# A change to a kernel

A Trainium2 kernel in raw Bass. Each change is traced through the code before it is run; then its result is given, and at the end why.

## The inputs

From the reference program:

~~~python
kernel_name = 'mk_adaln_ffn_d1_seqx_r4_7bb747'
~~~

The reference program's inputs, by name, type and shape:

~~~text
x: float32 [32, 64, 1024]
itok_B_8_3872: int32 [32]
L0_cond_log_dt: float32 [64]
L0_cond_C: float32 [64, 64, 2]
L0_cond_log_A_real: float32 [64, 64]
L0_cond_A_imag: float32 [64, 64]
L0_cond_D: float32 [64]
L0_ffn_gate_w: float32 [16, 1024]
L0_ffn_u: float32 [1792, 1024]
L0_ffn_g: float32 [1792, 1024]
L0_ffn_d: float32 [1024, 1792]
~~~

## The kernel

This version passes the check below. Parts that the changes do not touch are left out, as marked.

~~~python
import math
from contextlib import ExitStack
import concourse.bass as bass
from concourse import mybir
B, H, L = 32, 64, 1024
N = 64
P = 128
E, INTER, K = 16, 112, 2
TOK = B * H
C = L // P
HG = P // B
G = H // HG
LO = 32
SEG = 3 * LO
KROW = L + P
MT = -(-K * TOK // P) + E - 1
LEAST = K * TOK // P
LOG2E = 1.0 / math.log(2.0)
LN2_HI = 0.693359375
LN2_LO = math.log(2.0) - LN2_HI
TWO_PI = 2.0 * math.pi
TWO_PI_HI = 6.28125
TWO_PI_MID = round((TWO_PI - TWO_PI_HI) * 2**20) / 2**20
TWO_PI_LO = TWO_PI - TWO_PI_HI - TWO_PI_MID
ROUND = 1.5 * 2.0**23
PI_IN = 3.1415925
EXP_TERMS = 7
GU = 2 * INTER
IG = P + E
IGS = 512 // IG
MC = MT + 1
WB = 4
PIECES = ((0, 4), (4, 8), (8, 16), (16, 24), (24, K * G))
NONE = 4 * K * TOK
HALF_DOWN = (P - 1) / (2.0 * P)
def build(nc, x_time, x_rows, lengths, params, skip, gate_t, gu_t, d_t, out):
    fp32, i32, u32 = mybir.dt.float32, mybir.dt.int32, mybir.dt.uint32
    ALU, ACT, AX = mybir.AluOpType, mybir.ActivationFunctionType, mybir.AxisListType
    ctx = ExitStack()
    with ctx:
        def sb(name, shape, dt=fp32):
            return ctx.enter_context(nc.sbuf_tensor(name, shape, dt))
        def pb(name, shape, dt=fp32):
            return ctx.enter_context(nc.psum_tensor(name, shape, dt))
        def sem(name):
            return ctx.enter_context(nc.semaphore(name))
        k_rows = nc.dram_tensor("k_rows", [H, KROW], fp32)
        y_rows = nc.dram_tensor("y_rows", [TOK, L], fp32).ap()
        flat = sb("arena", [P, 2 * HG * L + H * 2 * LO + 2 * HG * C * B + 2 * C * P])
        toep = flat[:, 0:2 * HG * L].rearrange("p (s h l) -> p s h l", s=2, h=HG)
        at = 2 * HG * L
        mag = flat[:, at:at + H * 2 * LO].rearrange("p (h l) -> p h l", h=H)
        at += H * 2 * LO
        u_t = flat[:, at:at + 2 * HG * C * B].rearrange("p (s h n) -> p s h n", s=2, h=HG)
        at += 2 * HG * C * B
        y_t = flat[:, at:at + 2 * C * P].rearrange("p (s c n) -> p s c n", s=2, c=C)
        slot_row = flat[:, 0:K * G * P].rearrange("p (j r) -> p j r", j=K * G)
        slot_hot = flat[:, K * G * (P + 2 * MC):K * G * (P + 3 * MC)].rearrange("p (j n) -> p j n", j=K * G)
        slot_tile = flat[:, K * G * P:K * G * (P + 2 * MC)].rearrange("p (j n) -> p j n", j=K * G)
        par = sb("par", [P, 5, H])
        LOGDT, LOGA, AIM, CRE, CIM = range(5)
        skip_row = sb("skip_row", [1, H])
# ... lines 63 to 74 left out
        wave = sb("wave", [P, 2, HG, SEG])
        am = sb("am", [P, 2, HG, LO])
        am2 = sb("am2", [P, 2, HG, LO])
        bm = sb("bm", [P, 2, HG, LO])
        k_sb = sb("k_sb", [LO, 2, HG, LO])
        zero = sb("zero", [H, P])
        y_tok = sb("y_tok", [P, 2, C, IG])
        mask_t = sb("mask_t", [P, C, B])
        len_i = sb("len_i", [P, B], i32)
        len_f = sb("len_f", [P, B])
        time_col = sb("time_col", [P, C])
        ident = sb("ident", [P, P])
        ident_gate = sb("ident_gate", [P, C, IG])
        logits = sb("logits", [P, G, E])
        top_v = sb("top_v", [P, G, 8])
        top_i = sb("top_i", [P, G, 8], u32)
        iota_row = sb("iota_row", [P, P])
        not_before = sb("not_before", [P, P])
        ones = sb("ones", [P, P])
# ... lines 94 to 101 left out
        both = sb("both", [P, E, G])
# ... lines 103 to 129 left out
        od = sb("od", [P, 2, L])
        conv_ps = pb("conv_ps", [P, HG, 512])
        k_bank = pb("k_bank", [P, HG, LO])
        k_ps = k_bank[0:LO, :, :]
        later_ps = conv_ps[:, 0, 0:E * G].rearrange("p (e g) -> p e g", e=E)
        count_ps = conv_ps[:, 1, 0:E * G].rearrange("p (e g) -> p e g", e=E)
        table_ps = conv_ps[:, 2, 0:2 * MC]
        down_ps = conv_ps[:, 0:2, :]
        gu_ps = conv_ps[:, 2, 0:GU]
        hid_ps = conv_ps[0:INTER, 3, 0:P]
        turn_ps = pb("turn_ps", [P, -(-C // IGS), 512])
        ytr_ps = turn_ps[:, 0:2, :].rearrange("p b n -> p (b n)")
        par_in = sem("par_in")
        len_in = sem("len_in")
        gate_in = sem("gate_in")
        ys_cleared = sem("ys_cleared")
        x_copied = sem("x_copied")
# ... lines 147 to 171 left out
        toep_in = [sem(f"toep_in{i}") for i in range(2)]
        toep_first = [[sem(f"toep_first{p}_{h}") for h in range(HG)] for p in range(2)]
        u_in = [sem(f"u_in{i}") for i in range(2)]
        conv_done = sem("conv_done")
        conv_read = sem("conv_read")
        log_made = sem("log_made")
        post_done = sem("post_done")
        ytr_read = sem("ytr_read")
        top_made = sem("top_made")
        y_stored = [sem(f"y_stored{i}") for i in range(2)]
        starts_marked = sem("starts_marked")
        ident_copied = sem("ident_copied")
        top_found = sem("top_found")
        spread_made = sem("spread_made")
        spread_exp = sem("spread_exp")
        chosen_made = sem("chosen_made")
        counted = sem("counted")
        hot_made = sem("hot_made")
# ... lines 190 to 214 left out
        def tiles_in_use(eng):
            return eng.value_load(ends_i[0:1, E - 1:E], min_val=LEAST, max_val=MT)
        def pairs(eng, used, pair):
            pair(1)
            with eng.Fori(1, (LEAST - 1) // 4 + 1) as i:
                pair(2 * i)
                pair(2 * i + 1)
            with eng.Fori((LEAST - 1) // 2 + 1, (MT - 3) // 2) as i:
                with eng.If(used >= 2 * i + 1):
                    pair(i)
        def first_step(s):
            return min(s - (s + 1) % 2, MT - 2)
        def hs(g):
            return bass.ds(g * HG, HG)
        @block.sync
        def _(sp):
            sp.dma_start(par[:, :, :], params).then_inc(par_in, 16)
            sp.dma_start(skip_row[:, :], skip).then_inc(par_in, 16)
            sp.dma_start(len_i[:, :], lengths.partition_broadcast(P)).then_inc(len_in, 16)
            sp.dma_start(ident_gate[:, :, P:], gate_t).then_inc(gate_in, 16)
            def copy_x(q):
                part = slice(q * (TOK // 8), (q + 1) * (TOK // 8))
                sp.dma_start(out[part, :], x_rows[part, :]).then_inc(x_copied, 16)
            sp.wait_ge(ys_cleared, 1)
            sp.dma_start(out[TOK:, :], ys[:, 0, :]).then_inc(spare_out, 16)
            sp.wait_ge(zero_made, 1)
            sp.dma_start(k_rows.ap()[:, 0:P - 1], zero[:, 0:P - 1]).then_inc(pads_out, 16)
            for q in range(6):
                copy_x(q)
            sp.wait_ge(pads_out, 16)
            def load_expert(e):
                s = e % WB
                sp.dma_start(w_gu[:, s * C * GU:(s + 1) * C * GU], gu_t[e]).then_inc(w_in[s], 16)
                sp.dma_start(w_d[:, s * L:(s + 1) * L], d_t[e]).then_inc(w_in[s], 16)
            for g in range(G):
                p, i = g % 2, g // 2
                sp.wait_ge(k_added, g + 1)
                sp.dma_start(bass.AP(k_rows, g * HG * KROW + P - 1, [[LO, LO], [KROW, HG], [1, LO]]),
                             k_sb[:, p, :, :]).then_inc(k_stored[p], 16)
                if g >= 2:
                    sp.wait_ge(conv_done, (g - 1) * HG)
                sp.dma_start(u_t[:, p, :, :], x_time[:, g * HG:(g + 1) * HG, :]).then_inc(u_in[p], 16)
                sp.wait_ge(k_stored[p], 16 * (i + 1))
                if g < 2:
                    for h in range(HG):
# ... lines 260 to 268 left out
            for e in range(WB):
                sp.wait_ge(w_in[e % WB], 32)
                sp.sem_inc(weights_ready, 1)
            sp.wait_ge(ends_made, 1)
            sp.wait_ge(lists_made, 1)
            for e in range(WB, E):
                end = sp.value_load(ends_i[0:1, e - WB:e - WB + 1], min_val=1, max_val=MT)
                sp.wait_ge(down_done, end)
                load_expert(e)
                sp.wait_ge(w_in[e % WB], 32 * (e // WB + 1))
                sp.sem_inc(weights_ready, 1)
        @block.gpsimd
        def _(pool):
            made = [0]
            def link(ins):
                made[0] += 1
                ins.then_inc(pool_chain, 1)
                pool.wait_ge(pool_chain, made[0])
            nc.gpsimd.memset(zero[:, :], 0.0).then_inc(zero_made, 1)
            for k, m in ((0, LO), (1, LO), (2, 1)):
                nc.gpsimd.iota(steps[:, k * LO:(k + 1) * LO], [[m, LO]], base=0, channel_multiplier=0,
# ... lines 290 to 296 left out
            nc.gpsimd.iota(spare[:, :], [[0, 1]], base=TOK + 1, channel_multiplier=1,
                           allow_small_or_imprecise_dtypes=True)
            nc.gpsimd.memset(ys[:, :, :], 0.0).then_inc(ys_cleared, 1)
            nc.gpsimd.memset(ones[:, :], 1.0)
            link(nc.gpsimd.memset(not_before[:, :], 0.0))
# ... lines 302 to 307 left out
            def growth(lo, hi):
                nc.gpsimd.tensor_tensor(mag[:, lo:hi, :],
                                        decay[:, lo:hi].unsqueeze(2).to_broadcast([P, hi - lo, 2 * LO]),
                                        steps[:, LO:].unsqueeze(1).to_broadcast([P, hi - lo, 2 * LO]),
                                        ALU.mult).then_inc(growth_made, 1)
            def phases(g, p, first):
                if not first:
                    pool.wait_ge(angle_made, g - 1)
                nc.gpsimd.tensor_tensor(phase[:, p, :, :],
                                        omega[:, hs(g)].unsqueeze(2).to_broadcast([P, HG, SEG]),
                                        steps[:, :].unsqueeze(1).to_broadcast([P, HG, SEG]),
                                        ALU.mult).then_inc(phase_made, 1)
            def factors(g, p, first):
                pool.wait_ge(wave_made, g + 1)
                if not first:
                    pool.wait_ge(k_made, g - 1)
                bc = [P, HG, LO]
                nc.gpsimd.tensor_tensor(am[:, p, :, :], wave[:, p, :, 0:LO],
                                        cs_re[:, hs(g)].unsqueeze(2).to_broadcast(bc), ALU.mult).then_inc(am_steps, 1)
                nc.gpsimd.tensor_tensor(am2[:, p, :, :], wave[:, p, :, LO:2 * LO],
                                        cs_im[:, hs(g)].unsqueeze(2).to_broadcast(bc), ALU.mult).then_inc(am_steps, 1)
                nc.gpsimd.tensor_tensor(bm[:, p, :, :], wave[:, p, :, 2 * LO:], mag[:, hs(g), LO:],
                                        ALU.mult).then_inc(am_steps, 1)
                pool.wait_ge(am_steps, 4 * g + 3)
                nc.gpsimd.tensor_tensor(am[:, p, :, :], am[:, p, :, :], am2[:, p, :, :], ALU.add).then_inc(am_steps, 1)
                pool.wait_ge(am_steps, 4 * g + 4)
                nc.gpsimd.tensor_tensor(am[:, p, :, :], am[:, p, :, :], mag[:, hs(g), 0:LO],
                                        ALU.mult).then_inc(factors_made, 1)
# ... lines 336 to 339 left out
            phases(1, 1, True)
            link(nc.gpsimd.tensor_tensor(tmp[:, 22, :], tmp[:, 5, :], tmp[:, 5, :], ALU.mult))
            link(nc.gpsimd.tensor_tensor(tmp[:, 23, :], par[:, AIM, :], par[:, AIM, :], ALU.mult))
            nc.gpsimd.tensor_tensor(tmp[:, 22, :], tmp[:, 22, :], tmp[:, 23, :], ALU.add).then_inc(square_made, 1)
            growth(2 * HG, H)
            pool.wait_ge(coef_made, 2)
            pool.wait_ge(mag_made, 1)
            for p in range(2):
                factors(p, p, True)
                phases(2 + p, p, False)
            nc.gpsimd.tensor_copy(ident_gate[:, :, 0:P], ident[:, :].unsqueeze(1).to_broadcast([P, C, P])
                                  ).then_inc(ident_copied, 1)
            link(nc.gpsimd.memset(not_first[:, :, :], 1.0))
            nc.gpsimd.memset(not_first[:, :, 0:1], 0.0).then_inc(starts_marked, 1)
            pool.wait_ge(mag_made, 2)
            with pool.Fori(1, G // 2 - 1) as i:
                for p in range(2):
                    factors(2 * i + p, p, False)
# ... lines 358 to 370 left out
            def gather(t):
                if t >= 2:
                    pool.wait_ge(turned, t - 1)
                nc.gpsimd.indirect_dma_start(
                    out=ys[:, t % 2, :], out_offset=None, in_=y_rows,
                    in_offset=bass.IndirectOffsetOnAxis(ap=from_row[:, t:t + 1], axis=0),
                    bounds_check=TOK - 1, oob_is_err=False).then_inc(gathered[t % 2], 16)
            def scatter(t):
                pool.wait_ge(od_act, t + 1)
                pool.wait_ge(od_dve, t + 1)
                if t >= 1:
                    pool.wait_ge(scattered[(t - 1) % 2], 16 * ((t - 1) // 2 + 1))
                nc.gpsimd.indirect_dma_start(
                    out=out, out_offset=bass.IndirectOffsetOnAxis(ap=to_row[:, t:t + 1], axis=0),
                    in_=od[:, t % 2, :], in_offset=None, compute_op=ALU.add,
                    bounds_check=TOK + P - 1, oob_is_err=True).then_inc(scattered[t % 2], 16)
            pool.wait_ge(sources_made, 1)
            for p in range(2):
                pool.wait_ge(y_stored[p], 16 * (G // 2))
            gather(0)
            gather(1)
            gather(2)
            pool.wait_ge(lists_made, 1)
            pool.wait_ge(x_copied, 8 * 16)
            pool.wait_ge(spare_out, 16)
# ... lines 396 to 415 left out
        def _(act):
            act.wait_ge(growth_made, 1)
            nc.scalar.activation(mag[:, 0:2 * HG, :], mag[:, 0:2 * HG, :], ACT.Exp).then_inc(mag_made, 1)
            act.wait_ge(trig_in, 1)
            nc.scalar.activation(tmp[:, 10, :], tmp[:, 9, :], ACT.Sin, scale=0.5)
            nc.scalar.activation(tmp[:, 11, :], tmp[:, 9, :], ACT.Sin).then_inc(half_sin, 1)
            def waves(g, p, first):
                act.wait_ge(angle_made, g + 1)
                if not first:
                    act.wait_ge(factors_made, g - 1)
                nc.scalar.activation(wave[:, p, :, :], angle[:, p, :, :], ACT.Sin).then_inc(wave_made, 1)
            def rows_out(g, p, i, first):
                act.wait_ge(post_done, g + 1)
                if not first:
                    act.wait_ge(y_stored[p], 16 * i)
                    act.wait_ge(log_made, g - 1)
                full = C // IGS
                nc.scalar.copy(y_tok[:, p, 0:full * IGS, :].rearrange("p (b c) n -> p b (c n)", c=IGS),
                               turn_ps[:, 0:full, 0:IGS * IG]).then_inc(ytr_read, 1)
                nc.scalar.copy(y_tok[:, p, full * IGS:, :],
                               turn_ps[:, full, 0:(C - full * IGS) * IG].rearrange("p (c n) -> p c n", n=IG)
                               ).then_inc(ytr_read, 1)
                act.wait_ge(ytr_read, 2 * g + 2)
                act.dma_start(y_rows[bass.ds(g * P, P), :].rearrange("t (c n) -> t c n", n=P), y_tok[:, p, :, 0:P]
                              ).then_inc(y_stored[p], 16)
            for g in range(2):
                waves(g, g % 2, True)
            act.wait_ge(growth_made, 2)
            nc.scalar.activation(mag[:, 2 * HG:, :], mag[:, 2 * HG:, :], ACT.Exp).then_inc(mag_made, 1)
            for g in range(2, 5):
                waves(g, g % 2, False)
            for p in range(2):
                rows_out(p, p, 0, True)
                waves(5 + p, 1 - p, False)
            with act.Fori(1, (G - 6) // 2) as i:
                for p in range(2):
                    rows_out(2 * i + p, p, i, False)
                    waves(2 * i + 5 + p, 1 - p, False)
            for g in range(G - 6, G):
                rows_out(g, g % 2, g // 2, False)
                if g + 5 < G:
                    waves(g + 5, (g + 5) % 2, False)
            act.wait_ge(spread_made, 2)
            nc.scalar.activation(spread[:, :, :], spread[:, :, :], ACT.Exp)
            nc.scalar.activation(top2[:, :, :], top2[:, :, :], ACT.Exp).then_inc(spread_exp, 1)
            nc.scalar.activation(silu[:, 0, 0:1], len_f[:, 0:1], ACT.Silu)
            def turn_half(t, p, first):
                act.wait_ge(turned, t + 1)
                if not first:
                    act.wait_ge(gu_done, t - 1)
                nc.scalar.copy(ys_t[:, p, 0:C // 2, :], ytr_ps[:, 0:L // 2].rearrange("p (c n) -> p c n", n=P)
                               ).then_inc(yst_act, 1)
            def gate(t, p, first):
                act.wait_ge(gu_done, t + 1)
                if not first:
                    act.wait_ge(hid_made, t - 1)
                nc.scalar.activation(silu[:, p, :], gu_ps[:, 0:INTER], ACT.Silu).then_inc(silu_made, 1)
            def weigh_half(t, p, i, first):
                act.wait_ge(down_done, t + 1)
                act.wait_ge(weight_copied, t + 1)
                if not first:
                    act.wait_ge(scattered[p], 16 * i)
                nc.scalar.mul(od[:, p, 0:L // 2], down_ps[:, 0, :], weight_now[:, p:p + 1]).then_inc(od_act, 1)
            turn_half(0, 0, True)
# ... lines 480 to 487 left out
            def pair(i):
                for p in (1, 0):
                    gate(2 * i + 2 - p, p, False)
                    turn_half(2 * i + 3 - p, 1 - p, False)
                    weigh_half(2 * i + 1 - p, 1 - p, i, False)
            act.wait_ge(ends_made, 1)
            used = tiles_in_use(act)
            pairs(act, used, pair)
# ... lines 496 to 503 left out
        def _(dve):
            vec = nc.vector
            made = [0]
            def link(ins):
                made[0] += 1
                ins.then_inc(chain, 1)
                dve.wait_ge(chain, made[0])
            def links(*instructions):
                for ins in instructions:
                    ins.then_inc(chain, 1)
                made[0] += len(instructions)
                dve.wait_ge(chain, made[0])
            def tt(out, a, b, op):
                link(nc.vector.tensor_tensor(out, a, b, op))
            def ts(out, a, s1, s2, op0, op1):
                link(nc.vector.tensor_scalar(out, a, s1, s2, op0, op1))
            def stt(out, a, s, b, op0, op1):
                link(nc.vector.scalar_tensor_tensor(out, a, s, b, op0, op1))
            def t(i, n=1):
                return tmp[:, i, :] if n == 1 else tmp[:, i:i + n, :]
# ... lines 524 to 551 left out
            def angles(g, p, first):
                dve.wait_ge(phase_made, g + 1)
                off_t = off_turns[:, :].unsqueeze(1).to_broadcast([P, HG, SEG])
                off_r = off_rad[:, :].unsqueeze(1).to_broadcast([P, HG, SEG])
                ph, tu, an = phase[:, p, :, :], turns[:, p, :, :], angle[:, p, :, :]
                nc.vector.scalar_tensor_tensor(tu, ph, 1.0 / TWO_PI, off_t, ALU.mult, ALU.add).then_inc(angle_steps, 1)
                dve.wait_ge(angle_steps, 6 * g + 1)
                nc.vector.tensor_scalar(tu, tu, ROUND, ROUND, ALU.add, ALU.subtract).then_inc(angle_steps, 1)
                dve.wait_ge(angle_steps, 6 * g + 2)
                if not first:
                    dve.wait_ge(wave_made, g - 1)
                nc.vector.scalar_tensor_tensor(an, tu, -TWO_PI_HI, ph, ALU.mult, ALU.add).then_inc(angle_steps, 1)
                dve.wait_ge(angle_steps, 6 * g + 3)
                nc.vector.scalar_tensor_tensor(an, tu, -TWO_PI_MID, an, ALU.mult, ALU.add).then_inc(angle_steps, 1)
                dve.wait_ge(angle_steps, 6 * g + 4)
                nc.vector.scalar_tensor_tensor(an, tu, -TWO_PI_LO, an, ALU.mult, ALU.add).then_inc(angle_steps, 1)
                dve.wait_ge(angle_steps, 6 * g + 5)
                nc.vector.tensor_tensor(an, an, off_r, ALU.add).then_inc(angle_steps, 1)
                dve.wait_ge(angle_steps, 6 * g + 6)
                nc.vector.tensor_scalar(an, an, PI_IN, -PI_IN, ALU.min, ALU.max).then_inc(angle_made, 1)
# ... lines 572 to 601 left out
            def kernel_rows(g, p, i, first):
                dve.wait_ge(k_made, g + 1)
                if not first:
                    dve.wait_ge(k_stored[p], 16 * i)
                nc.vector.tensor_copy(k_sb[:, p, :, :], k_ps[:, :, :]).then_inc(k_copied, 1)
                dve.wait_ge(k_copied, g + 1)
                nc.vector.tensor_tensor(k_sb[0:1, p, :, 0], k_sb[0:1, p, :, 0], skip_row[0:1, hs(g)],
                                        ALU.add).then_inc(k_added, 1)
            def outputs(g, p, first):
                if not first:
                    dve.wait_ge(post_done, g - 1)
                for h in range(HG):
                    dve.wait_ge(conv_done, g * HG + h + 1)
                    nc.vector.tensor_tensor(y_t[:, p, :, h * B:(h + 1) * B],
                                            conv_ps[:, h, 0:C * B].rearrange("p (c b) -> p c b", c=C),
                                            mask_t[:, :, :], ALU.mult).then_inc(conv_read, 1)
            def router(g, p):
                dve.wait_ge(ytr_read, 2 * g + 2)
                nc.vector.reduce_sum(logits[:, bass.ds(g, 1), :], y_tok[:, p, :, P:].rearrange("p c e -> p e c"),
                                     AX.X).then_inc(log_made, 1)
            def choose(lo, hi):
                for g in range(lo, hi):
                    nc.vector.max(top_v[:, g, :], logits[:, g, :]).then_inc(top_found, 1)
                dve.wait_ge(top_found, hi)
                for g in range(lo, hi):
                    nc.vector.max_index(top_i[:, g, :], top_v[:, g, :], logits[:, g, :]).then_inc(top_made, 1)
                dve.wait_ge(top_made, hi)
                n = hi - lo
                link(nc.vector.tensor_copy(expert[:, :, lo:hi], top_i[:, lo:hi, 0:K].rearrange("p g k -> p k g")))
                links(*[nc.vector.tensor_tensor(chosen[:, k, lo:hi, :],
                                                expert[:, k, lo:hi].unsqueeze(2).to_broadcast([P, n, E]),
                                                iota_row[:, 0:E].unsqueeze(1).to_broadcast([P, n, E]),
                                                ALU.is_equal) for k in range(K)])
                nc.vector.tensor_tensor(both[:, :, lo:hi].rearrange("p e g -> p g e"), chosen[:, 0, lo:hi, :],
                                        chosen[:, 1, lo:hi, :], ALU.add).then_inc(chosen_made, 1)
                tt(spread[:, lo:hi, :], logits[:, lo:hi, :], top_v[:, lo:hi, 0:1].to_broadcast([P, n, E]), ALU.subtract)
                nc.vector.tensor_tensor(top2[:, :, lo:hi], top_v[:, lo:hi, 0:K].rearrange("p g k -> p k g"),
                                        top_v[:, lo:hi, 0].unsqueeze(1).to_broadcast([P, K, n]),
                                        ALU.subtract).then_inc(spread_made, 1)
# ... lines 641 to 643 left out
            for c in range(C):
                last = nc.vector.tensor_scalar(mask_t[:, c, :], len_f[:, :], time_col[:, c:c + 1], None,
                                               ALU.is_gt, ALU.bypass)
            last.then_inc(mask_ready, 1)
            kernel_rows(0, 0, 0, True)
            angles(1, 1, True)
            angles(2, 0, False)
            kernel_rows(1, 1, 0, True)
            angles(3, 1, False)
            dve.wait_ge(mask_ready, 1)
            kernel_rows(2, 0, 1, False)
            outputs(0, 0, True)
            angles(4, 0, False)
            kernel_rows(3, 1, 1, False)
            outputs(1, 1, True)
            router(0, 0)
            angles(5, 1, False)
            with dve.Fori(1, (G - 4) // 2) as i:
                for p in range(2):
                    kernel_rows(2 * i + 2 + p, p, i + 1, False)
                    outputs(2 * i + p, p, False)
                    router(2 * i + p - 1, 1 - p)
                    angles(2 * i + 4 + p, p, False)
            for g in range(G - 4, G):
                if g + 2 < G:
                    kernel_rows(g + 2, g % 2, (g + 2) // 2, False)
                if g == G - 1:
                    dve.wait_ge(log_made, G - 2)
                    choose(0, G - 2)
                outputs(g, g % 2, False)
                router(g - 1, (g - 1) % 2)
            router(G - 1, (G - 1) % 2)
            dve.wait_ge(log_made, G)
            choose(G - 2, G)
            dve.wait_ge(starts_marked, 1)
            dve.wait_ge(counted, 1)
            link(nc.vector.tensor_tensor_scan(run[:, :, :].rearrange("p e g -> p (e g)"),
                                              not_first[:, :, :].rearrange("p e g -> p (e g)"),
                                              conv_ps[:, 1, 0:E * G], 0.0, ALU.mult, ALU.add))
            dve.wait_ge(spread_exp, 1)
            links(vec.tensor_scalar(tiles[:, :], run[:, :, G - 1], 1.0 / P, HALF_DOWN, ALU.mult, ALU.add),
                  vec.reduce_sum(total[:, :], spread[:, :, :], AX.X))
            links(vec.tensor_scalar(tiles[:, :], tiles[:, :], ROUND, ROUND, ALU.add, ALU.subtract),
                  vec.reciprocal(total[:, :], total[:, :]))
# ... lines 688 to 733 left out
            def turn_rest(t, p, first):
                dve.wait_ge(turned, t + 1)
                if not first:
                    dve.wait_ge(gu_done, t - 1)
                nc.vector.tensor_copy(ys_t[:, p, C // 2:, :], ytr_ps[:, L // 2:].rearrange("p (c n) -> p c n", n=P)
                                      ).then_inc(yst_dve, 1)
            def hidden(t, p, first):
                dve.wait_ge(silu_made, t + 1)
                if not first:
                    dve.wait_ge(hid_turned, t - 1)
                nc.vector.tensor_tensor(hid[:, p, :], silu[:, p, :], gu_ps[:, INTER:], ALU.mult).then_inc(hid_made, 1)
            def hidden_turned(t, p, first):
                dve.wait_ge(hid_turned, t + 1)
                if not first:
                    dve.wait_ge(down_done, t - 1)
                nc.vector.tensor_copy(hid_t[:, p, :], hid_ps).then_inc(hid_read, 1)
            def weight_of(t, p, first):
                if not first:
                    dve.wait_ge(od_act, t - 1)
                    dve.wait_ge(od_dve, t - 1)
                nc.vector.tensor_copy(weight_now[:, p:p + 1], slot_weight[:, bass.ds(t, 1)]).then_inc(weight_copied, 1)
            def weigh_rest(t, p, i, first):
                dve.wait_ge(down_done, t + 1)
                dve.wait_ge(weight_copied, t + 1)
                if not first:
                    dve.wait_ge(scattered[p], 16 * i)
                nc.vector.tensor_scalar(od[:, p, L // 2:], down_ps[:, 1, :], weight_now[:, p:p + 1], None,
                                        ALU.mult, ALU.bypass).then_inc(od_dve, 1)
# ... lines 762 to 776 left out
            def pair(i):
                for p in (1, 0):
                    weight_of(2 * i + 2 - p, p, False)
                    hidden(2 * i + 2 - p, p, False)
                    turn_rest(2 * i + 3 - p, 1 - p, False)
                    weigh_rest(2 * i + 1 - p, 1 - p, i, False)
                    hidden_turned(2 * i + 2 - p, p, False)
# ... lines 784 to 795 left out
        def _(pe):
            def products(g, p, first):
                pe.wait_ge(factors_made, g + 1)
                if not first:
                    pe.wait_ge(k_copied, g)
                for h in range(HG):
                    last = nc.tensor.matmul(k_ps[:, h, :], am[:, p, h, :], bm[:, p, h, :], start=True, stop=True)
                last.then_inc(k_made, 1)
            def convolve_channel(g, h, p, first):
                if not first:
                    pe.wait_ge(conv_read, g * HG + h - HG + 1)
                for d in range(C):
                    last = nc.tensor.matmul(conv_ps[:, h, d * B:C * B], toep[:, p, h, d * P:(d + 1) * P],
                                            u_t[:, p, h, 0:(C - d) * B], start=(d == 0), stop=(d == C - 1))
                last.then_inc(conv_done, 1)
            def convolve_first(g, between):
                pe.wait_ge(u_in[g], 16)
                for h in range(HG):
                    pe.wait_ge(toep_first[g][h], 16)
                    convolve_channel(g, h, g, g == 0)
                    if h == 0:
                        between()
            def convolve(g, p, i, between=None):
                pe.wait_ge(u_in[p], 16 * (i + 1))
                pe.wait_ge(toep_in[p], 16 * i)
                for h in range(HG):
                    convolve_channel(g, h, p, False)
                    if h == 0 and between:
                        between()
            def stay_awake(n, bank):
                for _ in range(n):
                    nc.tensor.matmul(bank, ones[:, :], ones[:, :], start=True, stop=True)
            def post(g, p, first):
                pe.wait_ge(conv_read, g * HG + HG)
                if not first:
                    pe.wait_ge(ytr_read, 2 * g)
                for c in range(C):
                    last = nc.tensor.matmul(turn_ps[:, c // IGS, c % IGS * IG:(c % IGS + 1) * IG], y_t[:, p, c, :],
                                            ident_gate[:, c, :], start=True, stop=True)
                last.then_inc(post_done, 1)
            pe.wait_ge(gate_in, 16)
            pe.wait_ge(consts_made, 1)
            pe.wait_ge(coef_made, 2)
            stay_awake(4, turn_ps[:, 2, 0:P])
            products(0, 0, True)
            stay_awake(21, turn_ps[:, 2, 0:P])
            convolve_first(0, lambda: products(1, 1, False))
            for g in range(2, 4):
                products(g, g % 2, False)
            convolve_first(1, lambda: None)
            pe.wait_ge(ident_copied, 1)
            post(0, 0, True)
            products(4, 0, False)
            with pe.Fori(1, (G - 4) // 2) as i:
                for p in range(2):
                    convolve(2 * i + p, p, i)
                    post(2 * i + p - 1, 1 - p, False)
                    products(2 * i + 3 + p, 1 - p, False)
            for g in range(G - 4, G):
                if g + 1 == G:
                    convolve(g, g % 2, g // 2, lambda: post(g - 1, (g - 1) % 2, False))
                    continue
                convolve(g, g % 2, g // 2)
                post(g - 1, (g - 1) % 2, False)
                if g + 3 < G:
                    products(g + 3, (g + 3) % 2, False)
            post(G - 1, (G - 1) % 2, False)
            stay_awake(8, k_bank[:, :, :])
            pe.wait_ge(chosen_made, 2)
            nc.tensor.matmul(later_ps, not_before[:, :], both[:, :, :], start=True, stop=True)
            nc.tensor.matmul(count_ps, ones[:, :], both[:, :, :], start=True, stop=True).then_inc(counted, 1)
            stay_awake(30, k_bank[:, :, :])
            for q, (lo, hi) in enumerate(PIECES):
# ... lines 869 to 871 left out
                for j in range(lo, hi):
                    last = nc.tensor.matmul(table_ps, slot_row[:, j, :], slot_tile[:, j, :],
                                            start=(j == 0), stop=(j == K * G - 1))
            last.then_inc(table_made, 1)
            stay_awake(20, k_bank[:, :, :])
            def gate_up(t, p):
                buf = pe.value_load(tile_i[0:1, 0, bass.ds(t, 1)], min_val=0, max_val=WB - 1)
                need = pe.value_load(tile_i[0:1, 1, bass.ds(t, 1)], min_val=1, max_val=E)
                pe.wait_ge(weights_ready, need)
                pe.wait_ge(yst_act, t + 1)
                pe.wait_ge(yst_dve, t + 1)
                for c in range(C):
                    last = nc.tensor.matmul(gu_ps, ys_t[:, p, c, :], w_gu[:, bass.ds(buf * (C * GU) + c * GU, GU)],
                                            start=(c == 0), stop=(c == C - 1))
                last.then_inc(gu_done, 1)
            def turn(t, p, i):
                pe.wait_ge(gathered[p], 16 * (i + 1))
                for c in range(C):
                    last = nc.tensor.transpose(ytr_ps[:, c * P:(c + 1) * P], ys[:, p, c * P:(c + 1) * P], ident[:, :])
                last.then_inc(turned, 1)
            def down(t, p, first):
                buf = pe.value_load(tile_i[0:1, 0, bass.ds(t, 1)], min_val=0, max_val=WB - 1)
                pe.wait_ge(hid_read, t + 1)
                if not first:
                    pe.wait_ge(od_act, t)
                    pe.wait_ge(od_dve, t)
                for n in range(2):
                    last = nc.tensor.matmul(down_ps[:, n, :], hid_t[:, p, :],
                                            w_d[:, bass.ds(buf * L + n * (L // 2), L // 2)], start=True, stop=True)
                last.then_inc(down_done, 1)
            def turn_hidden(t, p):
                pe.wait_ge(hid_made, t + 1)
                nc.tensor.transpose(hid_ps, hid[:, p, :], ident[:, :]).then_inc(hid_turned, 1)
            turn(0, 0, 0)
            pe.wait_ge(experts_made, 1)
# ... lines 907 to 917 left out
            def pair(i):
                for p in (1, 0):
                    gate_up(2 * i + 2 - p, p)
                    turn(2 * i + 3 - p, 1 - p, i + 1)
                    down(2 * i + 1 - p, 1 - p, False)
                    turn_hidden(2 * i + 2 - p, p)
# ... lines 924 to 933 left out
def kernel(x, itok_B_8_3872, L0_cond_log_dt, L0_cond_C, L0_cond_log_A_real, L0_cond_A_imag, L0_cond_D,
           L0_ffn_gate_w, L0_ffn_u, L0_ffn_g, L0_ffn_d):
    import numpy as np
    import concourse.bacc as bacc
    from concourse.bass_utils import run_bass_kernel_spmd
    x = np.asarray(x)
    c = np.asarray(L0_cond_C)
    gu = np.stack([np.asarray(L0_ffn_g), np.asarray(L0_ffn_u)]).reshape(2, E, INTER, C, P)
    arrays = {
        "x_time": x.reshape(B, H, C, P)[:, :, :, ::-1].transpose(3, 1, 2, 0).reshape(P, H, C * B),
        "x_rows": x.transpose(1, 0, 2).reshape(TOK, L),
        "lengths": np.asarray(itok_B_8_3872),
        "params": np.tile(np.stack([np.broadcast_to(np.asarray(L0_cond_log_dt), (N, H)),
                                    np.asarray(L0_cond_log_A_real).T, np.asarray(L0_cond_A_imag).T,
                                    c[:, :, 0].T, c[:, :, 1].T], axis=1), (2, 1, 1)),
        "skip": np.asarray(L0_cond_D).reshape(1, H),
        "gate_t": np.asarray(L0_ffn_gate_w).reshape(E, C, P).transpose(2, 1, 0),
        "gu_t": gu.transpose(1, 4, 3, 0, 2).reshape(E, P, C * 2 * INTER),
        "d_t": np.asarray(L0_ffn_d).reshape(L, E, INTER).transpose(1, 2, 0),
    }
    arrays = {name: np.ascontiguousarray(a) for name, a in arrays.items()}
    nc = bacc.Bacc("TRN2", target_bir_lowering=False, num_devices=1)
    ins = [nc.dram_tensor(name, a.shape, mybir.dt.from_np(a.dtype), kind="ExternalInput").ap()
           for name, a in arrays.items()]
    out = nc.dram_tensor("out", (TOK + P, L), mybir.dt.float32, kind="ExternalOutput").ap()
# ... lines 959 to 962 left out
~~~

## The check

Each version is built for the chip and then run in the instruction-level simulator with its race detector on. The run must end, and the outputs must be finite and agree with the reference within bounds. A version can fail by a data race, a semaphore race, a deadlock, NaN or inf, wrong values, a read of memory that it has not written, or a refusal by the build. The simulator fills memory that was never written with NaN and refuses most reads of bytes that still belong to an earlier tile.

## Change 1, to the kernel above

~~~diff
--- before.py
+++ after.py
@@ -26,8 +26,7 @@
 PI_IN = 3.1415925
 EXP_TERMS = 7
 GU = 2 * INTER
-IG = P + E
-IGS = 512 // IG
+Q = 32
 MC = MT + 1
 WB = 4
 PIECES = ((0, 4), (4, 8), (8, 16), (16, 24), (24, K * G))
@@ -53,7 +52,7 @@
         at += H * 2 * LO
         u_t = flat[:, at:at + 2 * HG * C * B].rearrange("p (s h n) -> p s h n", s=2, h=HG)
         at += 2 * HG * C * B
-        y_t = flat[:, at:at + 2 * C * P].rearrange("p (s c n) -> p s c n", s=2, c=C)
+        y_t = flat[:, at:at + 2 * C * P].rearrange("p (s h c b) -> p s h c b", s=2, h=HG, c=C)
         slot_row = flat[:, 0:K * G * P].rearrange("p (j r) -> p j r", j=K * G)
         slot_hot = flat[:, K * G * (P + 2 * MC):K * G * (P + 3 * MC)].rearrange("p (j n) -> p j n", j=K * G)
         slot_tile = flat[:, K * G * P:K * G * (P + 2 * MC)].rearrange("p (j n) -> p j n", j=K * G)
@@ -78,13 +77,15 @@
         bm = sb("bm", [P, 2, HG, LO])
         k_sb = sb("k_sb", [LO, 2, HG, LO])
         zero = sb("zero", [H, P])
-        y_tok = sb("y_tok", [P, 2, C, IG])
+        y_blk = sb("y_blk", [P, 2, HG, C * Q])
         mask_t = sb("mask_t", [P, C, B])
         len_i = sb("len_i", [P, B], i32)
         len_f = sb("len_f", [P, B])
         time_col = sb("time_col", [P, C])
         ident = sb("ident", [P, P])
-        ident_gate = sb("ident_gate", [P, C, IG])
+        gate_w = sb("gate_w", [P, C, Q])
+        fold = sb("fold", [P, E])
+        parts = sb("parts", [P, 2, P])
         logits = sb("logits", [P, G, E])
         top_v = sb("top_v", [P, G, 8])
         top_i = sb("top_i", [P, G, 8], u32)
@@ -137,7 +138,9 @@
         down_ps = conv_ps[:, 0:2, :]
         gu_ps = conv_ps[:, 2, 0:GU]
         hid_ps = conv_ps[0:INTER, 3, 0:P]
-        turn_ps = pb("turn_ps", [P, -(-C // IGS), 512])
+        turn_ps = pb("turn_ps", [P, 3, 512])
+        gate_ps = turn_ps[:, 0:2, 0:P]
+        logit_ps = turn_ps[:, 2, 0:2 * E].rearrange("p (s e) -> p s e", s=2)
         ytr_ps = turn_ps[:, 0:2, :].rearrange("p b n -> p (b n)")
         par_in = sem("par_in")
         len_in = sem("len_in")
@@ -175,12 +178,14 @@
         conv_done = sem("conv_done")
         conv_read = sem("conv_read")
         log_made = sem("log_made")
-        post_done = sem("post_done")
-        ytr_read = sem("ytr_read")
+        blocks_made = sem("blocks_made")
+        gates_done = sem("gates_done")
+        parts_made = sem("parts_made")
+        logits_done = sem("logits_done")
+        fold_made = sem("fold_made")
         top_made = sem("top_made")
         y_stored = [sem(f"y_stored{i}") for i in range(2)]
         starts_marked = sem("starts_marked")
-        ident_copied = sem("ident_copied")
         top_found = sem("top_found")
         spread_made = sem("spread_made")
         spread_exp = sem("spread_exp")
@@ -231,7 +236,7 @@
             sp.dma_start(par[:, :, :], params).then_inc(par_in, 16)
             sp.dma_start(skip_row[:, :], skip).then_inc(par_in, 16)
             sp.dma_start(len_i[:, :], lengths.partition_broadcast(P)).then_inc(len_in, 16)
-            sp.dma_start(ident_gate[:, :, P:], gate_t).then_inc(gate_in, 16)
+            sp.dma_start(gate_w[:, :, :], gate_t).then_inc(gate_in, 16)
             def copy_x(q):
                 part = slice(q * (TOK // 8), (q + 1) * (TOK // 8))
                 sp.dma_start(out[part, :], x_rows[part, :]).then_inc(x_copied, 16)
@@ -347,8 +352,9 @@
             for p in range(2):
                 factors(p, p, True)
                 phases(2 + p, p, False)
-            nc.gpsimd.tensor_copy(ident_gate[:, :, 0:P], ident[:, :].unsqueeze(1).to_broadcast([P, C, P])
-                                  ).then_inc(ident_copied, 1)
+            link(nc.gpsimd.tensor_tensor(fold[:, :], ident[:, 0:E], ident[:, Q:Q + E], ALU.add))
+            link(nc.gpsimd.tensor_tensor(fold[:, :], fold[:, :], ident[:, 2 * Q:2 * Q + E], ALU.add))
+            nc.gpsimd.tensor_tensor(fold[:, :], fold[:, :], ident[:, 3 * Q:3 * Q + E], ALU.add).then_inc(fold_made, 1)
             link(nc.gpsimd.memset(not_first[:, :, :], 1.0))
             nc.gpsimd.memset(not_first[:, :, 0:1], 0.0).then_inc(starts_marked, 1)
             pool.wait_ge(mag_made, 2)
@@ -386,7 +392,7 @@
                     bounds_check=TOK + P - 1, oob_is_err=True).then_inc(scattered[t % 2], 16)
             pool.wait_ge(sources_made, 1)
             for p in range(2):
-                pool.wait_ge(y_stored[p], 16 * (G // 2))
+                pool.wait_ge(y_stored[p], 64 * (G // 2))
             gather(0)
             gather(1)
             gather(2)
@@ -424,20 +430,16 @@
                 if not first:
                     act.wait_ge(factors_made, g - 1)
                 nc.scalar.activation(wave[:, p, :, :], angle[:, p, :, :], ACT.Sin).then_inc(wave_made, 1)
-            def rows_out(g, p, i, first):
-                act.wait_ge(post_done, g + 1)
-                if not first:
-                    act.wait_ge(y_stored[p], 16 * i)
-                    act.wait_ge(log_made, g - 1)
-                full = C // IGS
-                nc.scalar.copy(y_tok[:, p, 0:full * IGS, :].rearrange("p (b c) n -> p b (c n)", c=IGS),
-                               turn_ps[:, 0:full, 0:IGS * IG]).then_inc(ytr_read, 1)
-                nc.scalar.copy(y_tok[:, p, full * IGS:, :],
-                               turn_ps[:, full, 0:(C - full * IGS) * IG].rearrange("p (c n) -> p c n", n=IG)
-                               ).then_inc(ytr_read, 1)
-                act.wait_ge(ytr_read, 2 * g + 2)
-                act.dma_start(y_rows[bass.ds(g * P, P), :].rearrange("t (c n) -> t c n", n=P), y_tok[:, p, :, 0:P]
-                              ).then_inc(y_stored[p], 16)
+            def rows_out(g, p):
+                act.wait_ge(blocks_made, g + 1)
+                for q in range(P // Q):
+                    act.dma_start(bass.AP(y_rows.tensor, g * P * L + q * C * Q, [[L, B], [B * L, HG], [1, C * Q]]),
+                                  y_blk[q * Q:(q + 1) * Q, p, :, :]).then_inc(y_stored[p], 16)
+            def partials(g, p, first):
+                act.wait_ge(gates_done, g + 1)
+                if not first:
+                    act.wait_ge(logits_done, g - 1)
+                nc.scalar.copy(parts[:, p, :], gate_ps[:, p, :]).then_inc(parts_made, 1)
             for g in range(2):
                 waves(g, g % 2, True)
             act.wait_ge(growth_made, 2)
@@ -445,16 +447,21 @@
             for g in range(2, 5):
                 waves(g, g % 2, False)
             for p in range(2):
-                rows_out(p, p, 0, True)
+                rows_out(p, p)
+                partials(p, p, True)
                 waves(5 + p, 1 - p, False)
             with act.Fori(1, (G - 6) // 2) as i:
                 for p in range(2):
-                    rows_out(2 * i + p, p, i, False)
+                    rows_out(2 * i + p, p)
+                    partials(2 * i + p, p, False)
                     waves(2 * i + 5 + p, 1 - p, False)
-            for g in range(G - 6, G):
-                rows_out(g, g % 2, g // 2, False)
+            for g in range(G - 6, G - 1):
+                rows_out(g, g % 2)
+                partials(g, g % 2, False)
                 if g + 5 < G:
                     waves(g + 5, (g + 5) % 2, False)
+            partials(G - 1, (G - 1) % 2, False)
+            rows_out(G - 1, (G - 1) % 2)
             act.wait_ge(spread_made, 2)
             nc.scalar.activation(spread[:, :, :], spread[:, :, :], ACT.Exp)
             nc.scalar.activation(top2[:, :, :], top2[:, :, :], ACT.Exp).then_inc(spread_exp, 1)
@@ -609,16 +616,22 @@
                                         ALU.add).then_inc(k_added, 1)
             def outputs(g, p, first):
                 if not first:
-                    dve.wait_ge(post_done, g - 1)
+                    dve.wait_ge(gates_done, g - 1)
+                    dve.wait_ge(blocks_made, g - 1)
                 for h in range(HG):
                     dve.wait_ge(conv_done, g * HG + h + 1)
-                    nc.vector.tensor_tensor(y_t[:, p, :, h * B:(h + 1) * B],
+                    nc.vector.tensor_tensor(y_t[:, p, h, :, :],
                                             conv_ps[:, h, 0:C * B].rearrange("p (c b) -> p c b", c=C),
                                             mask_t[:, :, :], ALU.mult).then_inc(conv_read, 1)
+            def block_rows(g, p, i, first):
+                dve.wait_ge(conv_read, g * HG + HG)
+                if not first:
+                    dve.wait_ge(y_stored[p], 64 * i)
+                nc.vector.transpose(y_blk[:, p, :, :].rearrange("p h n -> p (h n)"),
+                                    y_t[:, p, :, :, :].rearrange("p h c b -> p (h c b)")).then_inc(blocks_made, 1)
             def router(g, p):
-                dve.wait_ge(ytr_read, 2 * g + 2)
-                nc.vector.reduce_sum(logits[:, bass.ds(g, 1), :], y_tok[:, p, :, P:].rearrange("p c e -> p e c"),
-                                     AX.X).then_inc(log_made, 1)
+                dve.wait_ge(logits_done, g + 1)
+                nc.vector.tensor_copy(logits[:, bass.ds(g, 1), :], logit_ps[:, p:p + 1, :]).then_inc(log_made, 1)
             def choose(lo, hi):
                 for g in range(lo, hi):
                     nc.vector.max(top_v[:, g, :], logits[:, g, :]).then_inc(top_found, 1)
@@ -653,15 +666,18 @@
             dve.wait_ge(mask_ready, 1)
             kernel_rows(2, 0, 1, False)
             outputs(0, 0, True)
+            block_rows(0, 0, 0, True)
             angles(4, 0, False)
             kernel_rows(3, 1, 1, False)
             outputs(1, 1, True)
+            block_rows(1, 1, 0, True)
             router(0, 0)
             angles(5, 1, False)
             with dve.Fori(1, (G - 4) // 2) as i:
                 for p in range(2):
                     kernel_rows(2 * i + 2 + p, p, i + 1, False)
                     outputs(2 * i + p, p, False)
+                    block_rows(2 * i + p, p, i, False)
                     router(2 * i + p - 1, 1 - p)
                     angles(2 * i + 4 + p, p, False)
             for g in range(G - 4, G):
@@ -671,10 +687,13 @@
                     dve.wait_ge(log_made, G - 2)
                     choose(0, G - 2)
                 outputs(g, g % 2, False)
+                if g + 1 < G:
+                    block_rows(g, g % 2, g // 2, False)
                 router(g - 1, (g - 1) % 2)
             router(G - 1, (G - 1) % 2)
             dve.wait_ge(log_made, G)
             choose(G - 2, G)
+            block_rows(G - 1, (G - 1) % 2, (G - 1) // 2, False)
             dve.wait_ge(starts_marked, 1)
             dve.wait_ge(counted, 1)
             link(nc.vector.tensor_tensor_scan(run[:, :, :].rearrange("p e g -> p (e g)"),
@@ -808,6 +827,21 @@
                     last = nc.tensor.matmul(conv_ps[:, h, d * B:C * B], toep[:, p, h, d * P:(d + 1) * P],
                                             u_t[:, p, h, 0:(C - d) * B], start=(d == 0), stop=(d == C - 1))
                 last.then_inc(conv_done, 1)
+            def gates(g, p, first):
+                pe.wait_ge(conv_read, g * HG + HG)
+                if not first:
+                    pe.wait_ge(parts_made, g - 1)
+                for c in range(C):
+                    q = c % (P // Q)
+                    last = nc.tensor.matmul(gate_ps[q * Q:(q + 1) * Q, p, :], gate_w[:, c, :], y_t[:, p, :, c, :],
+                                            start=(c < P // Q), stop=(c >= C - P // Q))
+                last.then_inc(gates_done, 1)
+            def route(g, p, first):
+                pe.wait_ge(parts_made, g + 1)
+                if not first:
+                    pe.wait_ge(log_made, g - 1)
+                nc.tensor.matmul(logit_ps[:, p, :], parts[:, p, :], fold[:, :], start=True, stop=True
+                                 ).then_inc(logits_done, 1)
             def convolve_first(g, between):
                 pe.wait_ge(u_in[g], 16)
                 for h in range(HG):
@@ -815,24 +849,23 @@
                     convolve_channel(g, h, g, g == 0)
                     if h == 0:
                         between()
-            def convolve(g, p, i, between=None):
+                    if g == 1 and h == 0:
+                        pe.wait_ge(fold_made, 1)
+                        gates(0, 0, True)
+                    if g == 1 and h == 2:
+                        route(0, 0, True)
+            def convolve(g, p, i, second=False):
                 pe.wait_ge(u_in[p], 16 * (i + 1))
                 pe.wait_ge(toep_in[p], 16 * i)
                 for h in range(HG):
                     convolve_channel(g, h, p, False)
-                    if h == 0 and between:
-                        between()
+                    if h == 0:
+                        gates(g - 1, 1 - p, second)
+                    if h == 2:
+                        route(g - 1, 1 - p, second)
             def stay_awake(n, bank):
                 for _ in range(n):
                     nc.tensor.matmul(bank, ones[:, :], ones[:, :], start=True, stop=True)
-            def post(g, p, first):
-                pe.wait_ge(conv_read, g * HG + HG)
-                if not first:
-                    pe.wait_ge(ytr_read, 2 * g)
-                for c in range(C):
-                    last = nc.tensor.matmul(turn_ps[:, c // IGS, c % IGS * IG:(c % IGS + 1) * IG], y_t[:, p, c, :],
-                                            ident_gate[:, c, :], start=True, stop=True)
-                last.then_inc(post_done, 1)
             pe.wait_ge(gate_in, 16)
             pe.wait_ge(consts_made, 1)
             pe.wait_ge(coef_made, 2)
@@ -843,23 +876,21 @@
             for g in range(2, 4):
                 products(g, g % 2, False)
             convolve_first(1, lambda: None)
-            pe.wait_ge(ident_copied, 1)
-            post(0, 0, True)
             products(4, 0, False)
-            with pe.Fori(1, (G - 4) // 2) as i:
+            convolve(2, 0, 1, True)
+            products(5, 1, False)
+            convolve(3, 1, 1)
+            products(6, 0, False)
+            with pe.Fori(2, (G - 4) // 2) as i:
                 for p in range(2):
                     convolve(2 * i + p, p, i)
-                    post(2 * i + p - 1, 1 - p, False)
                     products(2 * i + 3 + p, 1 - p, False)
             for g in range(G - 4, G):
-                if g + 1 == G:
-                    convolve(g, g % 2, g // 2, lambda: post(g - 1, (g - 1) % 2, False))
-                    continue
                 convolve(g, g % 2, g // 2)
-                post(g - 1, (g - 1) % 2, False)
                 if g + 3 < G:
                     products(g + 3, (g + 3) % 2, False)
-            post(G - 1, (G - 1) % 2, False)
+            gates(G - 1, (G - 1) % 2, False)
+            route(G - 1, (G - 1) % 2, False)
             stay_awake(8, k_bank[:, :, :])
             pe.wait_ge(chosen_made, 2)
             nc.tensor.matmul(later_ps, not_before[:, :], both[:, :, :], start=True, stop=True)
@@ -938,7 +969,8 @@
     from concourse.bass_utils import run_bass_kernel_spmd
     x = np.asarray(x)
     c = np.asarray(L0_cond_C)
-    gu = np.stack([np.asarray(L0_ffn_g), np.asarray(L0_ffn_u)]).reshape(2, E, INTER, C, P)
+    gu = np.stack([np.asarray(L0_ffn_g), np.asarray(L0_ffn_u)]).reshape(2, E, INTER, C, P // Q, Q)
+    gu = gu.transpose(0, 1, 2, 4, 3, 5).reshape(2, E, INTER, C, P)
     arrays = {
         "x_time": x.reshape(B, H, C, P)[:, :, :, ::-1].transpose(3, 1, 2, 0).reshape(P, H, C * B),
         "x_rows": x.transpose(1, 0, 2).reshape(TOK, L),
@@ -947,7 +979,7 @@
                                     np.asarray(L0_cond_log_A_real).T, np.asarray(L0_cond_A_imag).T,
                                     c[:, :, 0].T, c[:, :, 1].T], axis=1), (2, 1, 1)),
         "skip": np.asarray(L0_cond_D).reshape(1, H),
-        "gate_t": np.asarray(L0_ffn_gate_w).reshape(E, C, P).transpose(2, 1, 0),
+        "gate_t": np.pad(np.asarray(L0_ffn_gate_w).reshape(E, C, P).transpose(2, 1, 0), ((0, 0), (0, 0), (0, Q - E))),
         "gu_t": gu.transpose(1, 4, 3, 0, 2).reshape(E, P, C * 2 * INTER),
         "d_t": np.asarray(L0_ffn_d).reshape(L, E, INTER).transpose(1, 2, 0),
     }
~~~

### Trace

1. Hunks in order.
- `IG`/`IGS` become `Q = 32`; the `y_t` view becomes (s, h, c, b).
- `y_tok` becomes `y_blk` [P,2,4,256]. `ident_gate` becomes `gate_w` [P,8,32], `fold` [P,16] and `parts` [P,2,128].
- `turn_ps` stays 3 banks: `gate_ps` is banks 0 and 1, and `logit_ps` is two 16-column slots of bank 2.
- `post_done`, `ytr_read` and `ident_copied` go. `blocks_made`, `gates_done`, `parts_made`, `logits_done` and `fold_made` come.
- SP loads `gate_w`. Pool builds `fold` and waits `64 * (G // 2)`.
- ACT gets the new `rows_out` and `partials`. DVE gets `block_rows` and a new `router`.
- PE gets `gates` and `route` inside `convolve`, with one Fori trip unrolled.
- On the host, `gu` is permuted and `gate_t` is padded.

2. Layout of y. The 32x32 block transpose gives `y_blk[32q+b, h, 32c+t] = y_t[32q+t, h, c, b]`. The store offset `g*P*L + q*256` with `[[L,B],[B*L,HG],[1,256]]` puts it in row g*128 + 32h + b at column 256q + 32c + t. Features of `y_rows` therefore run (q, c, t). The host reshapes `gu` to (c, q, t) and applies `transpose(0, 1, 2, 4, 3, 5)`, giving (q, c, t). `d_t` covers output features and keeps its order. The contraction matches. The Trainium skill's VectorE page describes the DVE transpose as independent 32x32 blocks, which is exactly the form used, SBUF to SBUF.

3. Logits. `gates` writes `gate_ps[32q:32q+32, p, :]` with q = c % 4. Flags: c=0..3 start, c=4..7 accumulate. Do the starts clear one another? The skill's PSUM page makes the zero region bank x written quadrants, and each c in 0..3 hits another quadrant, so no. M = 32 and N = 4*32 = 128. The output starts at 0/32/64/96, legal column tiles. Columns 16..31 of `gate_w` are padded with zeros by `np.pad`, so all 128 rows of `parts` are finite. `fold` sums `ident[:, 0:16]`, `[32:48]`, `[64:80]` and `[96:112]`, so `parts.T @ fold` gives [token, expert] in token order 32h + b, as `logits` needs.

4. `fold` writes. The first two operations go through `link`, and the third reads after that wait and raises `fold_made`. PE waits for it before `gates(0, 0, True)`, hence before `route(0)`. The `ident` read sits where the old copy read it.

5. `y_stored`. Each group adds 4*16 = 64. `block_rows(g, p, i)` waits 64*i with i = g//2: groups 0 and 1 skip, g=2 waits 64, g=11 waits 320, g=15 waits 448. The next group's four stores cannot be issued until `blocks_made` reaches g+1, so every increment counted belongs to earlier groups. Each wait is for their full total. Pool waits 512 on each parity before `gather`.

6. `y_t` reuse. `outputs(g)` waits `gates_done >= g-1` and `blocks_made >= g-1`, so both readers of group g-2 are done. For `outputs(15)`, `block_rows(13)` has run. The late `block_rows(15)` reads floats 14336..16383 of the arena; the slot views end at 32*(128+144) = 8704, so they miss it. `parts` reuse: `partials(g)` waits `logits_done >= g-1`. `gate_ps[p]`: `gates(g)` waits `parts_made >= g-1`.

7. Deadlock, first trips. PE runs `convolve_channel(1,0)`, then `gates(0)` (conv_read 4), then at h=2 `route(0)`, which needs `parts_made` 1. ACT reaches `partials(0)` after `waves(4)` and `rows_out(0)`. `waves(4)` needs `angles(4)`, which DVE runs after `block_rows(0)`. `kernel_rows(2)` needs `products(2)`, issued before `convolve_first(1)`. `kernel_rows(3)` comes after `angles(4)`, so no cycle. Middle: `route(g-1)` in `convolve(g)` needs `waves(g+3)`, `angles(g+3)` and `router(g-2)`, all fed by earlier PE work.

8. Deadlock, end. ACT does `partials(15)` before `rows_out(15)`. `rows_out(15)` waits `blocks_made` 16, raised after `choose(14,16)`, which needs `log_made` 16, `route(15)` and `parts_made` 16. That last is already raised by `partials(15)`. Acyclic.

9. PE unrolling. Old trip i=1 ran `products(5,1)` and `products(6,0)`; the new lines do the same. Fori(2,6) covers g = 4..11 and the tail 12..15. `products(15)` is in the tail through `g + 3 < G`. `convolve(2, 0, 1, True)` treats group 1 as first in its slot, and `convolve(3,1,1)` waits `parts_made >= 1`.

10. Bank 2. `route(g)` writes one 16-column slot while `router(g-1)` may read the other. Its explicit wait is only `log_made >= g-1`, meaning `router(g-2)`. Is `router(g-1)` ordered before it? Through g=11: ACT runs `waves(g+4)` before `partials(g)`, that needs `angles(g+4)`, and DVE issues this after `router(g-1)`. VectorE is a strict FIFO by the skill's TensorE page. Closed there.

11. Tail of the same question, g = 12..15: no waves remain. `route(12)` depends on `blocks_made` 13 through `rows_out(12)`, yet `router(11)` follows `block_rows(12)`. No semaphore closes it. The bytes are disjoint (columns 0..15 against 16..31). In time, the 16-column read begins right after `block_rows(12)`, while `route(12)` still needs four DMA issues, an ACT copy of 128 columns and a PE wait. For g=15, `router(14)` follows `outputs(15)` directly, while `route(15)` needs eight matmuls and a copy first. Overlap is unlikely, but a purely order-based bank check could object.

12. Build. `y_blk` is 8 KiB against the old `y_tok` of 9 KiB, and `gate_w` is smaller than `ident_gate`, so space shrinks. `bass.AP(y_rows.tensor, ...)` takes a loop-dependent offset in ACT's Fori; its shape [32,4,256] matches the source. Pool touches no PSUM.

13. Weighing. Data layout, counts and reuse all close. The riskiest access is `route` writing bank 2 beside `router` in the last four groups. Byte separation and the `log_made >= g-1` wait guard each slot, but not the whole bank. Next comes the loop-dependent AP offset. The likelier forecast is a pass, with a race report over bank 2 as the main alternative.

Verdict before the run: it passes the check (chance of passing: 62 in 100).

### Result

The version failed with a data race.

~~~text
PsumBankConflict: PSUM bank conflict (core 0): PE WRITE(turn_ps) and the earlier DVE READ(turn_ps) both use PSUM bank 7, partitions 0-31, and nothing orders them: the earlier instruction is DVE instruction #293 and engine PE is only synchronized with DVE instructions through #292.
Prior Instruction I-1992 : DVE TensorCopy wait:S[logits_done]>=12 out=[dt.float32@logits_set+176:[[256, 128], [1, 16]]] in=[dt.float32@turn_ps_set+1040:[[1536, 128], [1, 16]]]  update:S[log_made]++1
Current Instruction I-2989 :  PE Matmult wait:S[log_made]>=11 out=[dt.float32@turn_ps_set+1024:[[1536, 128], [1, 16]]] in=[dt.float32@fold_set:[[16, 128], [1, 16]], dt.float32@parts_set:[[256, 128], [1, 128]]] start_tensor_calc=True stop_tensor_calc=True tile_size=(128, 128) tile_position=(0, 0)  update:S[logits_done]++1
~~~

## Trying a fix

Step 11 found this fault. DVE #293, waiting `logits_done` >= 12, is `router(11)`; the PE Matmult waiting `log_made` >= 11 is `route(12)`. Bank 7 is `logit_ps`. The wait in `route` must count `router(g - 1)`, hence g.

~~~diff
--- before.py
+++ after.py
@@ -840,5 +840,5 @@
                 pe.wait_ge(parts_made, g + 1)
                 if not first:
-                    pe.wait_ge(log_made, g - 1)
+                    pe.wait_ge(log_made, g)
                 nc.tensor.matmul(logit_ps[:, p, :], parts[:, p, :], fold[:, :], start=True, stop=True
                                  ).then_inc(logits_done, 1)
~~~

Each `route(g)` from g = 2 now follows `router(g - 1)`; `route(1)` already does through `angles(5)` and `waves(5)`. No cycle arises: `router(g - 1)` needs `outputs(g)`, `products(g + 2)` and `route(g - 1)`, all fed by earlier PE work. What remains is a fault hidden after group 12, perhaps the late `block_rows(15)` against left-out uses of the arena. A pass is likelier. Chance of passing: 84 in 100.

The patched version passed the check.

The pass confirms the missing wait: the tail groups completed with no second fault showing. The patched version was not run on a chip. Adding `router(g - 1)` to what `route(g)` awaits cures the fault. It gives up no legal overlap: both slots of `logit_ps` lie in one bank on the same partitions, so a route must not run beside the previous group's logit read. `route(1)` still has no `log_made` wait and rests on the `waves(5)` path.

## Why change 1 failed

The rule comes from the message and from the Trainium skill's PSUM page: two engines must be ordered per bank and quadrant, and disjoint columns do not help. Before the change, `post` waited `ytr_read` at `2 * g`, which covered both ACT copies of every earlier group.

That page measures `PSUM_COLLISION`, status 1004 and wrong read data when such accesses overlap, so a chip is exposed; whether they would overlap in this kernel was not measured.

The trace in hindsight. Step 11 found the exact pair, said "No semaphore closes it", and then weighed it by duration: "Overlap is unlikely". Step 13 relied on byte separation although it admitted that the whole bank was unguarded. Disjoint columns and a slow path were taken for protection, while the check asks whether anything orders the two accesses. With no `waves` left to supply that order, the finding already decided the forecast.

Step 6 has a false number: `block_rows(15)` has p=1, so it reads floats 15360 to 16383, not 14336 to 16383. Its conclusion about the slot views stands. Step 10 holds, including g=11, where `angles(15)` follows `router(10)`.

To carry over. When a change double-buffers PSUM inside one bank and the slots share a quadrant, check that any two accesses by different engines to either slot are ordered, reads and writes alike, and recheck this in the tail, where other work that supplied the order has run out.
